# A change to a kernel

A Trainium2 kernel in raw Bass. Each change is traced through the code before it is run; then its result is given, and at the end why.

## The inputs

From the reference program:

~~~python
kernel_name = 'mk_decoder_postln_d1_seqx_r8_0944d7'
~~~

The reference program's inputs, by name, type and shape:

~~~text
x: float32 [4, 256, 256]
ctx_1024: float32 [4, 256, 128]
L0_attn_wq: float32 [256, 256]
L0_attn_bq: float32 [256]
L0_attn_wk: float32 [256, 256]
L0_attn_bk: float32 [256]
L0_attn_wv: float32 [256, 256]
L0_attn_bv: float32 [256]
L0_attn_wg: float32 [256, 256]
L0_attn_bg: float32 [256]
L0_attn_wo: float32 [256, 256]
L0_attn_bo: float32 [256]
L0_attn_gn_w: float32 [256]
L0_attn_gn_b: float32 [256]
L0_attn_gamma: float32 [16]
L0_xattn_in_proj_w: float32 [256, 128]
L0_xattn_conv_w: float32 [256, 4]
L0_xattn_conv_b: float32 [256]
L0_xattn_x_proj_w: float32 [40, 256]
L0_xattn_dt_proj_w: float32 [256, 8]
L0_xattn_dt_proj_b: float32 [256]
L0_xattn_A_log: float32 [256, 16]
L0_xattn_D: float32 [256]
L0_ffn_Wg: float32 [8, 256]
L0_ffn_W1: float32 [896, 256]
L0_ffn_W2: float32 [256, 896]
L0_ffn_W3: float32 [896, 256]
L0_ffn_A1: float32 [8, 32, 256]
L0_ffn_B1: float32 [8, 896, 32]
L0_ffn_A2: float32 [8, 32, 896]
L0_ffn_B2: float32 [8, 256, 32]
L0_ffn_A3: float32 [8, 32, 256]
L0_ffn_B3: float32 [8, 896, 32]
~~~

## The kernel

This version passes the check below. Parts that the changes do not touch are left out, as marked.

~~~python
import concourse.bass as bass
from concourse import mybir
from contextlib import ExitStack
B, S, H = 4, 256, 256
P = 128
NT, NH2 = S // P, H // P
HEADS, DH = 16, 16
GH = P // DH
DI, DS, DR, DC = 256, 16, 8, 4
E, R, F = 8, 32, 896
FM = F // P
EPS = 1e-5
NR = 2 * E + 2
UN = 2
UNITS = 2 * DS // UN
RING = 4
SKEW = 16
MASKS = 16 * (P // SKEW + 2)
CONSTS = 18 + E
VEC = {}
_at = 0
for _n, _w in (("bq", 2), ("bk", 2), ("bg", 2), ("gnw", 2), ("gnb", 2), ("cw", 2 * DC), ("cb", 2),
               ("dtb", 2), ("D", 2), ("alog", 2 * DS)):
    VEC[_n] = (_at, _at + _w)
    _at += _w
NVEC = _at
FFW = {}
_at = 0
for _n, _w in (("A1", 2 * 256), ("A3", 2 * 256), ("A2", FM * 256), ("W2", FM * H), ("B2", 2 * H)):
    FFW[_n] = (_at, _at + _w)
    _at += _w
NFFW = _at
SPLIT = ("W1", "W3", "B1", "B3")
BLOCK = F // 2
BLOCKS = len(SPLIT) * 2 * F // BLOCK
PER_W = 2 * F // BLOCK
FF_PIECES = [("W1",), ("W3",), ("B3",), ("A1", "A3"), ("A2",), ("W2",), ("B2",)]
PER = dict(
    x_in=16, xn_in=16, ctx_in=16, bc_out=16, b_in0=64, b_in1=64, c_in0=64, c_in1=64, y_out=16,
    gen_filled=21,
    conv_in=3, conv_step=6, conv_tanh=1, u_ready=1, dbl_ready=1, dt_parts=4, dt_exp=1, dt_log=1, dt_step=4,
# ... lines 42 to 48 stand in the diff
    xl_ready=1, am_ready=4, amh_ready=4, aml_ready=2, aml_pool=2,
    th_ready=14, s_ready=14, q3_ready=14, xs_ready=7, xsum_ready=7, xs_used=14,
    a2_ready=3, down_done=1, r3_ready=8, r3_pow=1, y_ready=2,
)
GIVEN = ("xs_used", "xsum_ready", "r3_ready", "a2_ready", "xs_ready", "s_ready", "q3_ready", "y_out")
READ = dict(IN=("conv_in", 3), Q=("q_ready", 2), K=("k_ready", 2), V=("v_ready", 4), DBL=("dbl_ready", 1),
            KN=("kd_ready", 1), DT=("dt_parts", 4), GATE=("gate_lin", 2), KV=("kv_ready", 1))
FIRST = ("IN", "Q", "DBL", "DT", "K", "V", "KN", "GATE", "KV")
LATER = ("IN", "Q", "DBL", "DT", "K", "V", "KN", "GATE", "KV")
GEN_END = [("sc_ready", i + 1) for i in range(8)] + [("gn_step", 6), ("gn_step", 9), ("r1_ready", 1), ("zT_ready", 1)]
G_SC = len(LATER)
(G_MEAN, G_VAR, G_OUT, G_Z) = range(G_SC + 8, G_SC + 12)
def order(b):
    return FIRST if b == 0 else LATER
MAIN = [(0, 0), (1, 0), (0, 1), (1, 1), (2, 0), (3, 0), (2, 1), (3, 1), (4, 0), (5, 0), (4, 1), (5, 1), (6, 0), (6, 1)]
XF = [("xl_ready", 1), ("lg_ready", 1), ("rtT_ready", 1), ("mk_ready", 1), ("mk_ready", 2), ("rw_ready", 1)] + [("q3_ready", n + 1) for n in range(len(MAIN))]
X_X2, X_LG, X_RT, X_MK, X_MD, X_RW, X_MAIN = range(7)
XF_BANK = [1, 0, 2, 0, 2, 0] + [(m + 1) % 2 for m, _ in MAIN]
XF_BANK_LAST = [1, 0, 2, 0, 2, 2] + [(m + 1) % 2 for m, _ in MAIN]
def xf_bank(fb, i):
    return (XF_BANK_LAST if fb == B - 1 else XF_BANK)[i]
HIGH_DVE = {1: (1, 0), 2: (1, 1), 3: (1, 2), 4: (1, 3)}
HIGH_ACT = {5: (3, 0), 6: (3, 1), 7: (3, 2), 8: (3, 3), 9: (2, 0), 10: (2, 1), 11: (2, 2), 12: (2, 3)}
LOW_POOL = {0: (0, 2), 1: (0, 3), 2: (1, 0), 3: (1, 1), 4: (1, 2), 5: (1, 3),
            8: (3, 0), 9: (3, 1), 10: (3, 2), 11: (3, 3), 12: (2, 0)}
HIGH_SEM = {0: ("dve_high", 0), 1: ("dve_high", PER_W), 2: ("act_high", PER_W), 3: ("act_high", 0)}
SCANS = [[0], [1], [2], [3, 4], [5], [6], [7], [8, 9], [10], [11, 12], [13, 14], [15], [], []]
SUMS = [[], [0], [1], [2], [3], [4, 5], [6], [7], [8], [9, 10], [11], [12], [13, 14], [15]]
DOWNS = {9: (0,), 10: (1, 2), 11: (3,), 12: (4,)}
DOWNS_LAST = {9: (0,), 10: (1,), 11: (2,)}
def downs(nb):
    return DOWNS if nb is not None else DOWNS_LAST
# ... lines 81 to 88 left out
def decoder_layer(nc, x, xT, ctxT, vec, rows, gamma, wattn, wssm, wdt, wroute, wff, wsp, out):
# ... lines 90 to 94 left out
    with ExitStack() as ctx:
        def sb(name, *shape, dtype=f32):
            return ctx.enter_context(nc.sbuf_tensor(name, list(shape), dtype))
# ... lines 98 to 131 left out
        dmask = sb("dmask", P, HEADS, P)
        qdec = sb("qdec", P, 2, P)
        ctx_sb = sb("ctx_sb", P, S)
        xpad = sb("xpad", P, 2, S + DC - 1)
        cv = sb("cv", P, 2, S)
        u = sb("u", P, 2, S)
        dbl = sb("dbl", DR + 2 * DS, S)
        yT = sb("yT", P, 2, S)
        dt_abs = yT
        dt_w = sb("dt_w", P, 2, S)
        dt_ln = dt_abs
        delta = dt_w
        du = cv
        brow = sb("brow", P, 2, UN, S)
        crow = sb("crow", P, 2, UN, S)
        decay = sb("decay", P, 2, UN, S)
        bT = sb("bT", P, NT, DS)
        ring = sb("ring", P, RING, UN, S)
        dt_pos = ring[:, 3]
        dt_e = ring[:, 1]
        cth = ring[:, 1]
        zT = yT
        xT_sb = sb("xT_sb", P, 2, S)
        xn_sb = sb("xn_sb", P, NT, H)
        q_sb = sb("q_sb", P, 2, S)
        qm = sb("qm", P, 2, 2, S)
        parity = sb("parity", P, 2)
        qd = sb("qd", P, 2, P)
        kT = sb("kT", P, 2, S)
        fth = sb("fth", P, 2, S)
        glin = fth
        gth = sb("gth", P, 2, S)
# ... lines 164 to 170 stand in the diff
        geps = sb("geps", P, 2, 2)
        gdev = sb("gdev", P, 2)
        gavg = sb("gavg", P, 2, 2)
        gsq = sb("gsq", P, 2)
        gvar = sb("gvar", P, 2)
        grs = sb("grs", P, 2)
        gscale = sb("gscale", P, 2)
        gms = sb("gms", P, 2)
        gshift = sb("gshift", P, 2)
        rlin = kT
        ro = rlin
        xb = xn_sb
        r1 = dt_w
        st = sb("st", P, NT, 6)
        ve = sb("ve", P, NT)
        mv = sb("mv", P, NT, 2)
        rs = sb("rs", P, NT)
        nm = sb("nm", P, NT)
        x1 = q_sb
        zth = rlin
        zs = zth
        r2 = r1
        x2 = sb("x2", P, NT, H)
        first_r1 = x2
        x2s = sb("x2s", P, 2, 2, S, dtype=f32r)
        lg = sb("lg", P, NT, E)
        le = sb("le", P, NT, E)
        pr = sb("pr", P, NT, E)
        eq = sb("eq", P, NT, E)
        mk1 = sb("mk1", P, NT, E)
        rt = sb("rt", P, NT, NR)
        mk0, md, ratio_high, ratio_low = rt[:, :, 0:E], rt[:, :, E:2 * E], rt[:, :, 2 * E], rt[:, :, 2 * E + 1]
        share = sb("share", P, NT)
        ratio = sb("ratio", P, NT)
        rtT = sb("rtT", NR, S, dtype=f32r)
        spreadw = sb("spreadw", NR, 5, P, dtype=f32r)
        t1 = sb("t1", P, NT)
        t2 = sb("t2", P, NT)
        top = sb("top", P, NT, 2)
        keep = sb("keep", P, NT, H)
        powrow = keep[0:HEADS, 0]
        xsum = sb("xsum", P, 2, S)
        work = sb("work", P, 14 * S)
        raw = [work[:, i * 2 * F:(i + 1) * 2 * F] for i in range(2)]
        b3_raw = [ap.rearrange("p k t -> p (k t)") for ap in (keep[:], xsum[:], cv[:], u[:])]
        spread_raw = work[0:NR, 4 * 2 * S:4 * 2 * S + 5 * P]
        tiles = lambda i, n: work[:, 2 * S * i:2 * S * (i + n)]
        xs = tiles(0, 2).rearrange("p (n t) -> p n t", n=4)
        a2m = tiles(2, 2).rearrange("p (k n t) -> p k n t", k=2, n=2)
        am_full = tiles(0, 4).rearrange("p (k n t) -> p k n t", k=4, n=2)
        mkT = tiles(4, 2).rearrange("p (k n t) -> p k n t", k=2, n=2)
        fq = tiles(6, 1).rearrange("p (n t) -> p n t", n=2)
        ratioT = sb("ratioT", P, S)
        am = sb("am", P, 2, 4, 2, S, dtype=f32r)
# ... lines 225 to 231 stand in the diff
        ve3 = sb("ve3", P, NT)
        mv3 = sb("mv3", P, NT, 2)
        rs3 = sb("rs3", P, NT)
        yo = keep
        gen = [ps(f"gen{i}", P, 512) for i in range(2)]
        xf = [ps(f"xf{i}", P, 2, S) for i in range(2)]
        a2p = [ps(f"a2p{i}", P, 2, S) for i in range(2)]
        ret = ps("ret", P, 2, S)
        acc = ps("acc", P, 2, S)
        xf.append(acc)
        duT, bT_ps = a2p[0], a2p[1]
        drives = [xf[0], xf[1], a2p[1]]
        dub = [brow[:, 0], brow[:, 1], crow[:, 0], crow[:, 1]]
        first_c = am[:].bitcast(f32).rearrange("p a k n t -> p (a k n) t")
        wflat = wsplit[:].rearrange("p q w t f -> p q w (t f)")
        sem = {n: ctx.enter_context(nc.semaphore(n)) for n in PER}
        for n in ("w_vec", "w_rows", "w_gamma", "w_attn", "w_ssm", "w_dt", "w_route", "w_ff", "pow_out", "mask_in",
                  "pool_const", "dve_const", "act_const", "pow_step", "spread_const", "w_raw0", "w_raw1", "w_rawb", "act_high", "dve_high", "w_low", "dve_low", "c_first0", "c_first1",
                  "bT_filled", "bT_ready", "duT_filled", "dub_ready"):
            sem[n] = ctx.enter_context(nc.semaphore(n))
        block = ctx.enter_context(nc.Block())
        def raw_block(w, c):
            return b3_raw[c][:, 0:BLOCK] if w == 3 else raw[w % 2][:, c * BLOCK:(c + 1) * BLOCK]
        def gen_at(b, i):
            return i % 2 if b == 0 or i < G_SC + 8 else 0
        def decay_of(b, i):
            return v3(gen[1][:], S) if b > 0 and i in BANKED else decay[:, SLOT.get(i, i % 2) if b > 0 else i % 2]
        def need(eng, name, b, n):
            value = b * PER[name] + n
            if value > 0:
                eng.wait_ge(sem[name], value + (name in GIVEN))
        def need_out(eng, b, units):
# ... lines 264 to 354 left out
        def _(pool):
# ... lines 356 to 372 left out
            pool.memset(vpad[:], 0.0).then_inc(pc, 1)
# ... lines 374 to 401 left out
            def decayed_queries(b):
# ... lines 403 to 406 left out
                pool.tensor_tensor(qd[:], q_sb[:, :, P:], qdec[:], ALU.mult).then_inc(sem["qd_ready"], 1)
            def bias(b):
                need(pool, "xn_in", b, 16)
                pool.tensor_tensor(xb[:], xn_sb[:], bo_row.unsqueeze(1).broadcast_to([P, NT, H]), ALU.add
                                   ).then_inc(sem["xb_ready"], 1)
# ... lines 412 to 427 left out
            def gated(b):
                need(pool, "ro_lin", b, 2)
                need(pool, "gate_ready", b, 1)
                pool.tensor_tensor(ro[:], rlin[:], gate[:], ALU.mult).then_inc(sem["ro_ready"], 1)
            def first(b, nb):
# ... lines 433 to 436 left out
                for i in range(UNITS):
                    first_times_c(b, i)
                    if i == 6:
                        root(b, gvar, grs, "gn_step", 9, "gn_pow")
# ... lines 441 to 446 left out
            def stage(b, fb, nb):
# ... lines 448 to 450 left out
                    need(pool, "dt_step", b, 4)
                    pool.tensor_tensor(du[:], delta[:], u[:], ALU.mult).then_inc(sem["du_ready"], 1)
                    drive_unit(b, 0)
                    drive_unit(b, 1)
                    decayed_queries(b)
                need(pool, "am_ready", fb, 4)
                pool.tensor_tensor(mkT[:, 1], mkT[:, 0], mkT[:, 1], ALU.add).then_inc(sem["mk1_ready"], 1)
                for i in (2, 3):
                    need(pool, "amh_ready", fb, i + 1)
                    slot = AM_ORDER[i]
                    pool.tensor_tensor(am[:, 1, slot], am_full[:, slot], am[:, 0, slot], ALU.subtract
                                       ).then_inc(sem["aml_pool"], 1)
                for n, (m, k) in enumerate(MAIN):
                    if b is not None:
                        if n == 7:
                            root(b, gvar, grs, "gn_step", 9, "gn_pow")
                        if n == 8:
                            gated(b)
                        if n == 11:
                            root(b, ve, rs, "r1_ready", 7, "r1_pow")
                        for i in SCANS[n]:
                            if i + 2 < UNITS:
                                drive_unit(b, i + 2)
                        if n == 3:
                            bias(b)
                    if k == 1:
                        if m == 0:
                            need(pool, "rw_ready", fb, 1)
                        need(pool, "q3_ready", fb, n + 1)
                        need(pool, "xs_used", fb, max(n - 3, 0))
                        need(pool, "xsum_ready", fb, MAIN[n - 4][0] + 1 if n >= 4 else 0)
                        pool.tensor_tensor(xs[:, n % 4], fq[:, m % 2], ratioT[:], ALU.mult).then_inc(sem["xs_ready"], 1)
# ... lines 483 to 489 stand in the diff
                        for i in SCANS[n][1:]:
                            times_c(b, i)
                    if b is not None and n == 13:
                        root(b, ve, rs, "r2_ready", 9, "r2_pow")
                if b is None:
                    root(fb, ve3, rs3, "r3_ready", 8, "r3_pow")
            pool.wait_ge(pc, CONSTS)
            batches(pool, first, stage)
        @block.scalar
        def _(act):
            act.wait_ge(sem["w_vec"], 16)
            act.activation(nega[:], v_("alog").rearrange("p (j n) -> p j n", j=2), ACT.Exp).then_inc(sem["act_const"], 1)
            act.wait_ge(sem["dve_const"], 3)
            act.wait_ge(sem["pool_const"], 1)
            def decays(b, i):
                j, c = i % 2, i // 2
                if i == 0:
                    need(act, "dt_step", b, 4)
                to = decay_of(b, i)
                if b == 0 or i not in BANKED:
                    need(act, "state_ready", b, {9: 4, 12: 5, 14: 10}.get(i, max(i - 1, 0)) if b > 0 else max(i - 1, 0))
                elif i == BANKED[0]:
                    need(act, "sc_ready", b, 7)
                    act.activation(to[:, :, 0:1], mhalf[:].unsqueeze(2), ACT.Copy, scale=0.0)
                else:
                    need(act, "state_ready", b, max(k for k in BANKED if k < i) + 1)
                for n in range(UN):
                    s_ = c * UN + n
                    act.activation(to[:, n, 1:], delta[:, j, 1:], ACT.Exp, scale=nega[:, j, s_:s_ + 1]
                                   ).then_inc(sem["decay_ready"], 1)
            def bank(b, name):
                i = G_Z if name == "Z" else order(b).index(name)
# ... lines 522 to 533 left out
            def queries(b):
                g = bank(b, "Q")
                need(act, "qd_ready", b, 0)
# ... lines 537 to 619 left out
            def norm_lin(b):
                need(act, "gn_step", b, 12)
                for t in range(2):
                    act.activation(rlin[:, t], ret[:, t], ACT.Identity, bias=gshift[:, t:t + 1],
                                   scale=gscale[:, t:t + 1]).then_inc(sem["ro_lin"], 1)
# ... lines 625 to 753 left out
        def _(pe):
            def mm(o, l, r, **kw):
                return pe.matmul(o, l, r, skip_group_check=True, **kw)
# ... lines 757 to 783 left out
            def project(b, name, w):
                g = gen_bank(b, name, S)
                for t in range(2):
                    for k in range(2):
                        last = mm(g[:, t], w[:, k, t * P:(t + 1) * P], xT_sb[:, k], start=(k == 0), stop=(k == 1))
                last.then_inc(sem["gen_filled"], 1)
            def context(b):
                need(pe, "ctx_in", b, 16)
                g = gen_bank(b, "IN", S)
                for j in range(2):
                    last = mm(g[:, j], w_in[:, j * P:(j + 1) * P], ctx_sb[:], start=True, stop=True)
                last.then_inc(sem["gen_filled"], 1)
            def low_rank(b):
                g = gen_bank(b, "DBL", S)
                need(pe, "u_ready", b, 1)
                for j in range(2):
                    last = mm(g[0:DR + 2 * DS, 0], w_xp[:, j], u[:, j], start=(j == 0), stop=(j == 1))
                last.then_inc(sem["gen_filled"], 1)
            def rates(b):
                need(pe, "u_ready", b, 1)
                for t in range(NT):
                    for j in range(2):
                        last = mm(bT_ps[:, 0, t * DS:(t + 1) * DS], u[:, j, t * P:(t + 1) * P], w_xp[:, j, DR:DR + DS],
# ... lines 807 to 826 left out
            def step_size(b):
                g = gen_bank(b, "DT", S)
                need(pe, "dbl_ready", b, 1)
                for j in range(2):
                    last = mm(g[:, j], wdt_sb[:, j * P:(j + 1) * P], dbl[0:DR, :], start=True, stop=True)
                last.then_inc(sem["gen_filled"], 1)
            def token_values(b):
                g = gen_bank(b, "V", H)
                for t in range(NT):
                    for k in range(2):
                        last = mm(g[:, t], xT_sb[:, k, t * P:(t + 1) * P], wv[:, k], start=(k == 0), stop=(k == 1))
# ... lines 838 to 844 left out
            def chunk_state(b):
# ... lines 846 to 848 left out
                for t in range(2):
                    for p_ in range(2):
                        last = mm(g[:, t], kd[:, t * P:(t + 1) * P], vpad[:, 0, p_, t * P:(t + 1) * P],
                                  start=(p_ == 0), stop=(p_ == 1))
                last.then_inc(sem["gen_filled"], 1)
            def flip_add(cols, src, first, last):
                for t in range(NT):
                    done = mm(acc[:, t, cols], src[:, t * P:(t + 1) * P], ident[:], is_transpose=True,
# ... lines 857 to 871 left out
            def base(fb, n):
# ... lines 873 to 878 left out
                for half in range(2):
                    for t in range(2):
                        for i, (wp, xp) in enumerate(PARTS):
                            mm(xf[XF_BANK[X_MAIN + n]][:, half], wsplit[:, wp, half, t, m * P:(m + 1) * P], x2s[:, xp, t],
                               start=(half == 0 and t == 0 and i == 0), stop=False)
            def hidden(fb, n, based):
# ... lines 885 to 891 left out
                for half in range(2):
# ... lines 893 to 899 left out
                    for t in range(2):
                        for wp, xp in PARTS:
                            last = mm(o[:, half], wsplit[:, wp, 2 + half, t, fs_], am[:, xp, 2 * half + k, t], start=False,
                                      stop=(t == 1 and wp == 1))
                last.then_inc(sem["xf_filled"], 1)
            def shrink(fb, n):
                m, k = MAIN[n]
                if k == 0:
                    need(pe, "q3_ready", fb, n + 1)
                else:
                    need(pe, "xs_ready", fb, m + 1)
                if n == 0:
                    need(pe, "am_ready", fb, 4)
                for t in range(2):
                    last = mm(a2p[k][:, t], A2[:, m, t * P:(t + 1) * P], xs[:, n % 4], start=(m == 0 and t == 0),
                              stop=(m == FM - 1))
                last.then_inc(sem["xs_used"], 1)
            def down(fb, m):
                need(pe, "xsum_ready", fb, m + 1)
                for t in range(NT):
                    mm(ret[:, t], xsums[m][:, t * P:(t + 1) * P], W2[:, m], start=(m == 0 and t == 0), stop=False)
            def spread_rows(fb, i):
                xf_free(fb, i)
                for t in range(1 if i == X_RW else 2):
                    last = mm(xf[xf_bank(fb, i)][:, t], spreadw[:, 2 * (i - X_MK) + t], rtT[:], start=True, stop=True)
                last.then_inc(sem["xf_filled"], 1)
            def scores(b, r):
                t = r // 2
                if r == 0:
                    need(pe, "k_ready", b, 2)
                need(pe, "qm_ready", b, t + 1)
                for k in range(2):
                    gen_free(b, G_SC + 2 * r + k)
                for chunk in range(2):
                    cs = slice(chunk * P, (chunk + 1) * P)
                    for k in range(2):
                        i, w = 2 * r + k, 2 * (r % 2) + k
                        rows = slice(32 * w, 32 * w + 32)
                        done = mm(gen[(G_SC + i) % 2][:, chunk * S:(chunk + 1) * S].rearrange("p (a i) -> p a i", a=2),
# ... lines 939 to 965 stand in the diff
                need(pe, "r2_ready", b, 1)
                g = v3(gen[gen_at(b, G_Z)][:], H)
                for t in range(NT):
                    for j in range(2):
                        last = pe.transpose(g[:, t, j * P:(j + 1) * P], zs[:, j, t * P:(t + 1) * P], ident[:])
                last.then_inc(sem["gen_filled"], 1)
            def group_mean(b):
                gen_free(b, G_MEAN)
                need(pe, "gn_step", b, 5)
                mm(gen[gen_at(b, G_MEAN)][:, 0:4], headavg[:], gmv[:].rearrange("p t s -> p (t s)"), start=True, stop=True
                   ).then_inc(sem["gen_filled"], 1)
            def group_var(b):
                gen_free(b, G_VAR)
                need(pe, "gn_step", b, 8)
                mm(gen[gen_at(b, G_VAR)][:, 0:2], headavg[:], gsq[:], start=True, stop=True).then_inc(sem["gen_filled"], 1)
            def attention_out(b):
                gen_free(b, G_OUT)
                need(pe, "ro_ready", b, 1)
                g = v3(gen[gen_at(b, G_OUT)][:], H)
                for t in range(NT):
                    for k in range(2):
                        last = mm(g[:, t], ro[:, k, t * P:(t + 1) * P], wo[:, k], start=(k == 0), stop=(k == 1))
                last.then_inc(sem["gen_filled"], 1)
            def expert_inputs(half, w):
                for t in range(2):
                    for k in range(2):
                        last = mm(a2p[half][:, t], w[:, k, t * P:(t + 1) * P], x2T[:, k], start=(k == 0), stop=(k == 1))
                last.then_inc(sem["a_filled"], 1)
            def first(b, nb):
                pe.wait_ge(sem["w_ssm"], 16)
                context(b)
                pe.wait_ge(sem["w_attn"], 16)
                need(pe, "x_in", b, 16)
                project(b, "Q", wq)
                low_rank(b)
                rates(b)
                pe.wait_ge(sem["w_dt"], 16)
                step_size(b)
                project(b, "K", wk)
                token_values(b)
                pe.wait_ge(sem["pool_const"], CONSTS)
                token_keys(b)
                project(b, "GATE", wg)
                flip_inputs(b)
                drive(b, 0)
                drive(b, 1)
                chunk_state(b)
# ... lines 1013 to 1020 stand in the diff
                        drive(b, 2)
                        start_y(b, None)
                    else:
                        add_states(b, i - 1)
                    if i == 5:
                        group_mean(b)
                    if i == 6:
                        group_var(b)
                    if i == 9:
                        attention_out(b)
                    if i == 14:
                        token_z(b)
                context(nb)
                add_states(b, UNITS - 1)
                need(pe, "x_in", nb, 16)
                project(nb, "Q", wq)
                seam(b, None, None)
                low_rank(nb)
            def flip_x2(fb):
                xf_free(fb, X_X2)
                need(pe, "x2_ready", fb, 2)
                o = xf[XF_BANK[X_X2]]
                for t in range(NT):
                    for k in range(2):
                        last = pe.transpose(o[:, k, t * P:(t + 1) * P], x2[:, t, k * P:(k + 1) * P], ident[:])
                last.then_inc(sem["xf_filled"], 1)
            def logits(fb):
                xf_free(fb, X_LG)
                need(pe, "x2T_ready", fb, 1)
                pe.wait_ge(sem["w_route"], 16)
                for t in range(NT):
                    for k in range(2):
                        last = mm(xf[XF_BANK[X_LG]][:, 0, t * E:(t + 1) * E], x2T[:, k, t * P:(t + 1) * P], wroute_sb[:, k],
                                  start=(k == 0), stop=(k == 1))
                last.then_inc(sem["xf_filled"], 1)
            def end_sum(fb):
                need(pe, "a2_ready", fb, 3)
                for t in range(NT):
                    for k in range(2):
                        last = mm(ret[:, t], a2m[:, 0, k, t * P:(t + 1) * P], B2[:, k], start=False, stop=(k == 1))
                last.then_inc(sem["down_done"], 1)
            def seam(b, fb, nb):
# ... lines 1063 to 1066 left out
                if fb is not None:
                    for m in range(sum(len(ms) for ms in downs(nb).values()), FM - (nb is not None)):
# ... lines 1069 to 1081 left out
                    need(pe, "state_ready", b, UNITS)
                expert_inputs(0, A1)
                if nb is not None:
                    low_rank(nb)
                    if fb is not None:
                        end_sum(fb)
            def later(b, fb):
                if b is not None:
                    step_size(b)
                expert_inputs(1, A3)
                xf_free(fb, X_RT)
                need(pe, "rt_step", fb, 16)
                for n in range(NT):
                    last = mm(xf[XF_BANK[X_RT]][0:NR, 0, n * P:(n + 1) * P], rt[:, n], ident[:], start=True, stop=True)
                last.then_inc(sem["xf_filled"], 1)
                base(fb, 0)
                need(pe, "rtT_ready", fb, 1)
                spread_rows(fb, X_MK)
                spread_rows(fb, X_MD)
                if b is not None:
                    project(b, "K", wk)
                    token_values(b)
                    token_keys(b)
                else:
                    base(fb, 1)
                spread_rows(fb, X_RW)
                if b is not None:
                    project(b, "GATE", wg)
                    chunk_state(b)
                    scores(b, 0)
            def stage(b, fb, nb):
                later(b, fb)
# ... lines 1114 to 1121 stand in the diff
                    if n >= LAG:
                        shrink(fb, n - LAG + (n == len(MAIN) - 1))
                        if b is None and MAIN[n - LAG][1] == 1:
                            if MAIN[n - LAG][0] == 0:
                                need(pe, "rw_ready", fb, 1)
                                need(pe, "r3_ready", fb, 0)
                            down(fb, MAIN[n - LAG][0])
                    if b is not None:
                        if n == len(MAIN) - 1:
                            token_z(b)
                        if n == 0:
                            start_y(b, fb)
                        else:
                            for i in SUMS[n]:
                                add_states(b, i)
                        if n == 5:
                            group_mean(b)
                        if n == 6:
                            group_var(b)
                        if n == 9:
                            attention_out(b)
                            need(pe, "ro_lin", b, 2)
                        for m in downs(nb).get(n, ()):
                            down(fb, m)
                shrink(fb, len(MAIN) - 1)
                if b is not None:
                    seam(b, fb, nb)
                else:
                    down(fb, FM - 1)
                    end_sum(fb)
            batches(pe, first, stage)
        @block.vector
        def _(dve):
# ... lines 1155 to 1189 left out
            def token_values(b):
                g = bank(b, "V", H)
                pairs = lambda ap: ap.rearrange("p (w a d) -> p w a d", a=2, d=DH)
                for t in range(NT):
                    for p_ in range(2):
                        dve.tensor_tensor(pairs(vpad[:, t, p_])[:, :, p_], pairs(g[:, t])[:, :, p_],
                                          pairs(bv_row)[:, :, p_], ALU.add).then_inc(sem["v_ready"], 1)
# ... lines 1197 to 1203 left out
                step_sum(b)
            def step_small(b):
                need(dve, "dt_exp", b, 1)
                dve.tensor_scalar(dt_w[:], dt_e, 1.0, -1.0, ALU.add, ALU.add).then_inc(sem["dt_step"], 1)
                need(dve, "dt_step", b, 1)
                dve.tensor_tensor(dt_w[:], dt_e, dt_w[:], ALU.subtract).then_inc(sem["dt_step"], 1)
            def step_sum(b):
                need(dve, "dt_step", b, 2)
                need(dve, "dt_log", b, 1)
                dve.tensor_tensor(dt_w[:], dt_w[:], dt_ln[:], ALU.add).then_inc(sem["dt_step"], 1)
                need(dve, "dt_step", b, 3)
                need(dve, "dt_parts", b, 4)
                dve.tensor_tensor(delta[:], dt_w[:], dt_pos[:], ALU.add).then_inc(sem["dt_step"], 1)
            def chunk_state(b):
                g = bank(b, "KV", P)
                dve.tensor_tensor(kv[:], g[:, 0:2], headblk[:].unsqueeze(1).broadcast_to([P, 2, P]), ALU.mult
                                  ).then_inc(sem["kv_ready"], 1)
            def gate_silu(b):
                need(dve, "gate_tanh", b, 1)
                dve.scalar_tensor_tensor(gate[:], gth[:], 1.0, glin[:], ALU.add, ALU.mult).then_inc(sem["gate_ready"], 1)
            def scan(b, i):
                flat = lambda ap: ap.rearrange("p n t -> p (n t)")
                need(dve, "decay_ready", b, UN * (MADE.index(i) + 1))
                need(dve, "drive_ready", b, i + 1)
                unit = flat(ring[:, i % RING])
                dve.tensor_tensor_scan(unit, flat(decay_of(b, i)), unit, 0.0,
                                       ALU.mult, ALU.add).then_inc(sem["state_ready"], 1)
            def times_c(b, i):
                j, c = i % 2, i // 2
                need(dve, f"c_in{c % 2}", b - 1, 16 * (c // 2 + 1))
                need(dve, "state_ready", b, i + 1)
                unit = ring[:, i % RING]
# ... lines 1236 to 1243 stand in the diff
            def masked_inputs(fb, which):
                for i in which:
                    slot = AM_ORDER[i]
                    need(dve, "mk_ready", fb, slot % 2 + 1)
                    dve.tensor_tensor(am_full[:, slot], a2p[slot // 2][:], mkT[:, slot % 2], ALU.mult
                                      ).then_inc(sem["am_ready"], 1)
            def norm_stats(b, src, st_, mv_, ve_, ready, n):
                need(dve, ready, b, n)
                for t in range(NT):
                    dve.bn_stats(st_[:, t], src[:, t]).then_inc(sem[ready], 1)
                need(dve, ready, b, n + 2)
                dve.memset(ve_[:], EPS).then_inc(sem[ready], 1)
                for t in range(NT):
                    dve.bn_aggr(mv_[:, t], st_[:, t]).then_inc(sem[ready], 1)
                need(dve, ready, b, n + 5)
                dve.tensor_tensor(ve_[:], mv_[:, :, 1], ve_[:], ALU.add).then_inc(sem[ready], 1)
            def norm_shift(b, mv_, rs_, nm_, pow_, done):
                need(dve, pow_, b, 1)
                dve.scalar_tensor_tensor(nm_[:], mv_[:, :, 0], -1.0, rs_[:], ALU.mult, ALU.mult).then_inc(sem[done], 1)
            def norm_apply(b, src, mv_, rs_, dst, pow_, done):
                need(dve, pow_, b, 1)
                for t in range(NT):
                    dve.tensor_scalar(dst[:, t], src[:, t], mv_[:, t, 0:1], rs_[:, t:t + 1], ALU.subtract, ALU.mult
                                      ).then_inc(sem[done], 1)
            def first_scan(b, i):
                flat = lambda ap: ap.rearrange("p n t -> p (n t)")
                need(dve, "decay_ready", b, UN * (i + 1))
                need(dve, "drive_ready", b, i + 1)
                if i >= RING:
                    need(dve, "y_part", b, i - RING + 2)
                dve.tensor_tensor_scan(flat(ring[:, i % RING]), flat(decay[:, i % 2]), flat(drives[i % 3][:]), 0.0,
                                       ALU.mult, ALU.add).then_inc(sem["state_ready"], 1)
# ... lines 1276 to 1326 left out
                route(b, 1)
            def end_sum(fb):
                need(dve, "down_done", fb, 1)
                need(dve, "keep_ready", fb, 1)
                for t in range(NT):
                    dve.scalar_tensor_tensor(r3[:, t], ret[:, t], share[:, t:t + 1], keep[:, t], ALU.mult, ALU.add
                                             ).then_inc(sem["r3_ready"], 1)
            def later(b, fb):
                if fb > 0:
                    end_sum(fb - 1)
                if b is not None:
                    step_small(b)
                if fb > 0:
                    norm_stats(fb - 1, r3, st3, mv3, ve3, "r3_ready", 2)
                if b is not None:
                    step_sum(b)
                if fb > 0:
                    norm_apply(fb - 1, r3, mv3, rs3, yo, "r3_pow", "y_ready")
                need(dve, "a_filled", fb, 2)
                dve.wait_ge(sem["w_low"], BLOCKS - PER_W + 1)
                masked_inputs(fb, (0, 1))
                if b is not None:
                    token_values(b)
                    token_keys(b)
                for i in range(2):
                    need(dve, "amh_ready", fb, i + 1)
                    slot = AM_ORDER[i]
                    dve.tensor_tensor(am[:, 1, slot], am_full[:, slot], am[:, 0, slot], ALU.subtract
                                      ).then_inc(sem["aml_ready"], 1)
                if b is not None:
                    chunk_state(b)
                masked_inputs(fb, (2, 3))
# ... lines 1359 to 1365 stand in the diff
                dve.memset(geps[:, :, 1], EPS).then_inc(sem["gn_step"], 1)
                for t in range(2):
                    dve.bn_aggr(gmv[:, t], gst[:, t]).then_inc(sem["gn_step"], 1)
            def group_mean(b):
                need(dve, "gen_filled", b, G_MEAN + 1)
                dve.tensor_tensor(gavg[:], gen[gen_at(b, G_MEAN)][:, 0:4].rearrange("p (t s) -> p t s", t=2), geps[:],
                                  ALU.add).then_inc(sem["gn_step"], 1)
                need(dve, "gn_step", b, 6)
                dve.tensor_tensor(gdev[:], gmv[:, :, 0], gavg[:, :, 0], ALU.subtract).then_inc(sem["gn_step"], 1)
                need(dve, "gn_step", b, 7)
                dve.tensor_tensor(gsq[:], gdev[:], gdev[:], ALU.mult).then_inc(sem["gn_step"], 1)
            def group_var(b):
                need(dve, "gen_filled", b, G_VAR + 1)
                dve.tensor_tensor(gvar[:], gen[gen_at(b, G_VAR)][:, 0:2], gavg[:, :, 1], ALU.add).then_inc(sem["gn_step"], 1)
            def group_scale(b):
                need(dve, "gn_pow", b, 1)
                dve.tensor_tensor(gscale[:], grs[:], v_("gnw"), ALU.mult).then_inc(sem["gn_step"], 1)
                need(dve, "gn_step", b, 10)
                dve.tensor_tensor(gms[:], gscale[:], gavg[:, :, 0], ALU.mult).then_inc(sem["gn_step"], 1)
                need(dve, "gn_step", b, 11)
                dve.tensor_tensor(gshift[:], v_("gnb"), gms[:], ALU.subtract).then_inc(sem["gn_step"], 1)
            def attended(b, r1):
                g = bank(b, G_OUT, H)
                need(dve, "xb_ready", b, 1)
                dve.tensor_tensor(r1[:], g, xb[:], ALU.add).then_inc(sem["r1_ready"], 1)
                norm_stats(b, r1, st, mv, ve, "r1_ready", 1)
            def z_gate(b):
                need(dve, "z_tanh", b, 1)
                dve.scalar_tensor_tensor(zs[:], zth[:], 1.0, x1[:], ALU.add, ALU.mult).then_inc(sem["r2_ready"], 1)
            def crossed(b):
                need(dve, "y_part", b, UNITS + 1)
                need(dve, "zT_ready", b, 1)
# ... lines 1398 to 1509 left out
                    did(dve.tensor_tensor(ratio_low, ratio[:], ratio_high, ALU.subtract))
                if part_ == 2:
                    did(dve.tensor_tensor(t1[:], top[:, :, 0], top[:, :, 1], ALU.add))
                    did(dve.reciprocal(t2[:], t1[:]))
                    did(dve.scalar_tensor_tensor(share[:], top[:, :, 0], 0.5, t2[:], ALU.mult, ALU.mult))
            batches(dve, first, stage)
def kernel(**inputs):
    import numpy as np
    import concourse.bacc as bacc
    from concourse import mybir
    from concourse.bass_utils import run_bass_kernel_spmd
    a = {k: np.asarray(v) for k, v in inputs.items()}
    g = lambda n: a["L0_" + n]
    def cols(m):
        m = m.reshape(m.shape[0], -1)
        return m.reshape(-1, P, m.shape[1]).transpose(1, 0, 2).reshape(P, -1)
    flatT = lambda m: m.reshape(-1, m.shape[-1]).T
    vecs = np.concatenate([cols(g(n)) for n in ("attn_bq", "attn_bk", "attn_bg", "attn_gn_w", "attn_gn_b", "xattn_conv_w",
                                                "xattn_conv_b", "xattn_dt_proj_b", "xattn_D", "xattn_A_log")], axis=1)
    rows = np.stack([g("attn_bv"), g("attn_bo")])
    wattn = np.concatenate([cols(g(n)) for n in ("attn_wq", "attn_wk", "attn_wv", "attn_wg", "attn_wo")], axis=1)
    wssm = np.concatenate([flatT(g("xattn_in_proj_w")), cols(flatT(g("xattn_x_proj_w")))], axis=1)
    lora = lambda m: m.transpose(0, 2, 1).reshape(E * R, -1)
    wff = np.concatenate([cols(m) for m in (
        flatT(g("ffn_A1")), flatT(g("ffn_A3")), flatT(g("ffn_A2")), flatT(g("ffn_W2")), lora(g("ffn_B2")))], axis=1)
    x = a["x"]
    arrays = {
        "x": x.reshape(B, NT, P, H).transpose(0, 2, 1, 3),
        "xT": x.transpose(0, 2, 1).reshape(B, 2, P, S).transpose(0, 2, 1, 3),
        "ctxT": a["ctx_1024"].transpose(0, 2, 1),
        "vec": vecs, "rows": rows, "gamma": g("attn_gamma").reshape(HEADS, 1), "wattn": wattn, "wssm": wssm,
        "wdt": flatT(g("xattn_dt_proj_w")), "wroute": cols(flatT(g("ffn_Wg"))), "wff": wff,
# ... lines 1542 to 1548 stand in the diff
    got = run_bass_kernel_spmd(nc, [arrays], core_ids=[0]).results[0]["out_y"]
    return got.transpose(0, 2, 1, 3).reshape(B, S, H)
~~~

## The check

Each version is built for the chip and then run in the instruction-level simulator with its race detector on. The run must end, and the outputs must be finite and agree with the reference within bounds. A version can fail by a data race, a semaphore race, a deadlock, NaN or inf, wrong values, a read of memory that it has not written, or a refusal by the build. The simulator fills memory that was never written with NaN and refuses most reads of bytes that still belong to an earlier tile.

## Change 1, to the kernel above

~~~diff
--- before.py
+++ after.py
@@ -42,7 +42,7 @@
     du_ready=1, decay_ready=2 * DS, drive_ready=UNITS, state_ready=UNITS, out_ready=UNITS, out_dve=UNITS - 4, out_pool=4,
     y_init=2, y_part=UNITS + 1, zT_ready=1,
     q_ready=2, qm_ready=2, qd_ready=1, k_ready=2, gate_lin=2, gate_tanh=1, gate_ready=1, v_ready=4, kd_ready=1,
-    kv_ready=1, sc_ready=8, av_done=4, gn_step=12, gn_pow=1, ro_lin=2, ro_ready=1, xb_ready=1,
+    kv_ready=1, sc_ready=8, av_done=2, gn_step=12, gn_pow=1, ro_lin=2, ro_ready=1, xb_ready=1,
     r1_ready=7, r1_pow=1, r1_shift=1, r2_shift=1, x1_ready=2, z_tanh=1, r2_ready=9, r2_pow=1, x2_ready=2, x2T_ready=2,
     lg_ready=1, lg_exp=1, rt_step=19,
     xf_filled=20, a_filled=2, rtT_ready=1, mk_ready=2, rw_ready=1, keep_ready=1, mk1_ready=1,
@@ -164,7 +164,7 @@
         gate = gth
         vpad = sb("vpad", P, NT, 2, H)
         kv = sb("kv", P, 2, P)
-        sc = sb("sc", P, 2, 4, P)
+        sc = sb("sc", P, 4, 4, P)
         kd = sc[:, 0, 0:2].rearrange("p a i -> p (a i)")
         gst = sb("gst", P, 2, 6)
         gmv = sb("gmv", P, 2, 2)
@@ -225,7 +225,7 @@
         fs = fth
         x2T = xsum
         xsums = [xsum[:, m] for m in range(2)]
-        xsums += [sc[:, s // 2, 2 * (s % 2):2 * (s % 2) + 2].rearrange("p h i -> p (h i)") for s in range(4)]
+        xsums += [sc[:, k, 0:2].rearrange("p h i -> p (h i)") for k in range(4)]
         xsums += [qd[:].rearrange("p t i -> p (t i)")]
         r3 = keep
         st3 = sb("st3", P, NT, 6)
@@ -483,7 +483,7 @@
                         early = MAIN.index((m, 0))
                         need(pool, "xs_ready", fb, m + 1)
                         if b is not None and m == 2:
-                            need(pool, "av_done", b, 4)
+                            need(pool, "av_done", b, 2)
                         pool.tensor_tensor(xsums[m], xs[:, early % 4], xs[:, n % 4], ALU.add
                                            ).then_inc(sem["xsum_ready"], 1)
                     if b is not None:
@@ -939,27 +939,26 @@
                                   kT[rows, t, cs], qm[rows, t, :, cs], start=True, stop=True)
                         if chunk == 1:
                             done.then_inc(sem["gen_filled"], 1)
-            def values(b, r):
-                t = r // 2
-                need(pe, "sc_ready", b, 2 * r + 2)
-                if r == 0:
+            def values(b, t):
+                need(pe, "sc_ready", b, 4 * t + 4)
+                if t == 0:
                     need(pe, "ro_lin", b, 0)
                     if b > 1:
                         need(pe, "r3_ready", b - 2, 2)
                     need(pe, "v_ready", b, 4)
+                else:
+                    need(pe, "kv_ready", b, 1)
+                    need(pe, "qd_ready", b, 1)
                 for chunk in range(2):
                     cs = slice(chunk * P, (chunk + 1) * P)
                     for p_ in range(2):
-                        for k in range(2):
-                            w = 2 * (r % 2) + k
+                        for w in range(4):
                             last = mm(ret[32 * w:32 * w + 32, t, cs],
-                                      vpad[:, chunk, p_, t * P + 32 * w:t * P + 32 * w + 32], sc[:, k, 2 * chunk + p_],
+                                      vpad[:, chunk, p_, t * P + 32 * w:t * P + 32 * w + 32], sc[:, w, 2 * chunk + p_],
                                       start=(t == 0 and chunk == 0 and p_ == 0), stop=(p_ == 1 and chunk == 0))
-                if r % 2 == 1:
-                    if r == 1:
-                        need(pe, "kv_ready", b, 1)
-                        need(pe, "qd_ready", b, 1)
-                    last = mm(ret[:, t, P:], kv[:, t], qd[:, t], start=False, stop=True)
+                if t == 1:
+                    for k in range(2):
+                        last = mm(ret[:, k, P:], kv[:, k], qd[:, k], start=False, stop=True)
                 last.then_inc(sem["av_done"], 1)
             def token_z(b):
                 gen_free(b, G_Z)
@@ -1013,8 +1012,8 @@
                 for i in range(UNITS):
                     if i > 0 and i + 2 < UNITS:
                         drive(b, i + 2)
-                    if 1 <= i <= 4:
-                        values(b, i - 1)
+                    if i in (2, 4):
+                        values(b, i // 2 - 1)
                     if i < 4:
                         scores(b, i)
                     if i == 0:
@@ -1114,8 +1113,8 @@
                 for n in range(len(MAIN)):
                     if n == len(MAIN) - 1:
                         shrink(fb, n - LAG)
-                    if b is not None and 1 <= n <= 4:
-                        values(b, n - 1)
+                    if b is not None and n in (2, 4):
+                        values(b, n // 2 - 1)
                     if b is not None and 1 <= n < 4:
                         scores(b, n)
                     hidden(fb, n, n == 0 or n == 1 and b is None)
@@ -1236,8 +1235,8 @@
                 dve.tensor_tensor(unit, unit, crow[:, c % 2], ALU.mult).then_inc(sem["out_dve"], 1)
             def decayed(b, i):
                 need(dve, "gen_filled", b, G_SC + i + 1)
-                need(dve, "av_done", b, i // 2)
-                dve.tensor_tensor(sc[:, i % 2].rearrange("p (c a) i -> p c a i", c=2),
+                need(dve, "av_done", b, i // 4)
+                dve.tensor_tensor(sc[:, i % 4].rearrange("p (c a) i -> p c a i", c=2),
                                   gen[(G_SC + i) % 2][:].rearrange("p (c a i) -> p c a i", c=2, a=2),
                                   dmask[:, 2 * i:2 * i + 2].unsqueeze(1).broadcast_to([P, 2, 2, P]),
                                   ALU.mult).then_inc(sem["sc_ready"], 1)
@@ -1359,7 +1358,7 @@
                 if b is not None:
                     gate_silu(b)
             def group_stats(b):
-                need(dve, "av_done", b, 4)
+                need(dve, "av_done", b, 2)
                 for t in range(2):
                     dve.bn_stats(gst[:, t], ret[:, t]).then_inc(sem["gn_step"], 1)
                 need(dve, "gn_step", b, 2)
@@ -1542,7 +1541,7 @@
         "wsp": np.stack([cols(m) for m in (flatT(g("ffn_W1")), flatT(g("ffn_W3")), lora(g("ffn_B1")), lora(g("ffn_B3")))]),
     }
     arrays = {"in_" + k: np.ascontiguousarray(v) for k, v in arrays.items()}
-    nc = bacc.Bacc("TRN2", target_bir_lowering=False, num_devices=1)
+    nc = bacc.Bacc("TRN2", target_bir_lowering=False, num_devices=1, dynamic_dma_scratch_size=2048)
     args = [nc.dram_tensor(k, v.shape, mybir.dt.from_np(v.dtype), kind="ExternalInput").ap() for k, v in arrays.items()]
     out = nc.dram_tensor("out_y", (B, P, NT, H), mybir.dt.float32, kind="ExternalOutput").ap()
     decoder_layer(nc, *args, out)
~~~

### Trace

1. The hunks in order.
   - `PER`: `av_done` goes from 4 to 2 per batch.
   - `sc` goes from `[P, 2, 4, P]` to `[P, 4, 4, P]`. `kd` stays `sc[:, 0, 0:2]`.
   - `xsums[2..5]` become `sc[:, k, 0:2]`, k = 0..3.
   - Pool, m == 2: the wait is now `av_done` 2.
   - PE `values(b, t)` replaces `values(b, r)`. It writes the `ret` bank, reads `vpad`, `sc`, `kv` and `qd`, and waits for `sc_ready` 4t+4.
   - PE `first`: values at i = 2, 4. PE `stage`: values at n = 2, 4.
   - DVE `decayed`: slot `i % 4`, wait `av_done` i//4.
   - DVE `group_stats`: `av_done` 2.
   - `Bacc(...)` gains `dynamic_dma_scratch_size=2048`.

2. Space. Old `sc` is 2·4·128·4 = 4096 bytes per partition and the new one is 8192, so growth is 4096 bytes. The Trainium skill, in the SBUF page, puts the descriptor carveout at 16 KiB out of 224 KiB. If the argument sizes that carveout, 2048 bytes frees 14336, more than 4096. Whether any Pool DMA needs more ring than that rests on left-out lines, and the skill gives no minimum ring size. The printed lines show no overflow, though a residual risk stays.

3. Slot mapping. `decayed(b, i)` writes slot i%4, with `(c a)` index 2c+a. `scores(b, r)` makes i = 2r+k, using rows of quadrant w = 2(r%2)+k and t = r//2. For i = 0: slot 0, w 0, t 0. For i = 3 (r=1, k=1): slot 3, w 3, t 0. For i = 5 (r=2, k=1): slot 1, w 1, t 1. For i = 7: slot 3, w 3, t 1. `values(b, t)` reads `sc[:, w, 2 * chunk + p_]` for w = 0..3. Slot equals w and t equals i//4 every time, so each quadrant multiplies its own head pair.

4. Does the first write of each quadrant still clear the bits, and only once? `ret` is `[P, 2, 256]` fp32 = 2048 bytes, one bank. With t=0, chunk=0, p_=0, the four w matmuls have start=True, each on its own 32-partition quadrant. The skill's PSUM page says the clear covers the bank times the quadrants written, so w=1 leaves quadrant 0 alone. p_=1 then adds. Chunk 1 p_=0 finds clear bits and overwrites, and p_=1 adds. At t=1, columns 256..511 have clear bits, so p_=0 overwrites and p_=1 adds. Nothing later uses start=True there before the statistics.

5. The `kv` matmuls now come after t == 1, for k = 0 and 1, onto `ret[:, k, P:]` with start=False. Those columns were written by chunk 1 of t=0 and t=1 in all four quadrants, so the bits are set and the product is added. Operands are `kv[:, k]` and `qd[:, k]`, the same pairs as before. Only the fp32 order relative to other columns changes, so the sums are unaffected.

6. Are `kv` and `qd` still intact when t=0's product reads them at n = 4 instead of n = 2? `kv` is written by DVE `chunk_state` of the batch; the next writer waits for the next batch's `gen_filled`, behind this matmul in the PE queue. `qd` is overwritten as `xsums[6]` by Pool at m = 6, after the m = 2 wait on `av_done`. Both readiness waits stand before the t=1 matmuls. Both operands are protected.

7. Semaphore counts. `values` increments `av_done` twice per batch, the new PER. Values for b=0: 1, 2; b=1: 3, 4; b=3: 7, 8. `decayed(0, 3)` has no wait (value 0), `decayed(0, 4)` waits 1, `decayed(1, 0)` waits 2, `decayed(3, 7)` waits 7. Pool and `group_stats` wait for 2b+2. `av_done` is not in `GIVEN`. All increments come from PE, where matmuls complete in program order, so the last one stands for all.

8. Can a slot be overwritten while being read? Slots 0..3 for i = 4..7 wait for `av_done` 2b+1, which comes with the last t=0 matmul. Next batch's i = 0..3 wait for 2b+2, all of the former batch. Closed by those waits.

9. Does the wait chain close on itself? PE in a stage: scores 0 in `later`; n=1 scores 1; n=2 values 0 then scores 2; n=3 scores 3; n=4 values 1. values 0 needs `sc_ready` 4, from scores 0 and 1. scores 2 needs the banks freed by i = 2, 3, already drained. scores 3 needs i = 4, 5 drained; i = 4 waits for values 0, which is earlier on PE. values 1 needs 8, after scores 3. The old code demanded `sc_ready` 4 at n=2 and 8 at n=4 too, and `decayed` 4 then waited for values at n=2. So no wait is tighter. `first` has the same order over i. The left-out DVE placement of `decayed` meets no new demand.

10. `ret` reuse. `values(b, 0)` keeps `ro_lin` b·2 and `r3_ready` (b-2)·8+3, but starts at n=2 rather than n=1. Between them PE writes no `ret`: `down` for live b begins at n=9, after `ro_lin` 2. The later start cannot expose anything.

11. `xsums[2..5]` in the wider tile. `sc[:, k, 0:2]` is `[P, 2, 128]`, flattened to 256 contiguous columns, as S needs. Pool's m=2 write (n=6) waits for `av_done` 2b+2, covering reads of all slots; m = 3, 4, 5 follow on Pool. Readers are `down(fb, 2..5)` on PE. Where a next batch follows, the next writers of those bytes are `kd` (slot 0) and `decayed` 0..3, which wait for `gen_filled` counts of the next batch. Those matmuls stand behind `down` m = 2..5, the last issued in `seam`. Order holds for slots 2 and 3 as for 0 and 1.

12. `kd` against `decayed(b, 0)`: `chunk_state` reads `kd` before scores 0 on PE, and `decayed` 0 waits for `gen_filled` of G_SC+1, so that read is finished. In the final stage (b None) Pool writes without an `av_done` wait, but it already met 2·3+2 = 8 in the stage before.

13. Weighing. No fault appears in mapping, bits, counts or order. The riskiest new access is `decayed(b, 4)` overwriting slot 0, closed by `need(dve, "av_done", b, i // 4)`. What remains is the smaller DMA scratch, whose users, if any, are not printed. The forecast is a pass.

Verdict before the run: it passes the check (chance of passing: 86 in 100).

### Result

The version passed the check. It also gave the right result on a Trainium2 chip.

## Why change 1 passed

A near version deadlocked:

~~~text
DeadlockException: Deadlock detected!
simulate(): machine quiescent with 20 timeline(s) still parked — deadlock:
  Core 0: PE waits for PL, PL waits for PE.
  Core 0: PE is stuck at I-2305 (Matmult, kernel.py:756): xs_ready (Sem174) is 4 and must be >= 5. PL I-431 (TensorTensor, kernel.py:482) would add 1, but comes 6 instructions after I-420, where PL is stuck; 24 more instructions would add to it.
  Core 0: PL is stu
~~~

From that version to this one:

~~~diff
--- before.py
+++ after.py
@@ -484,5 +484,5 @@
                         need(pool, "xs_ready", fb, m + 1)
                         if b is not None and m == 2:
-                            need(pool, "av_done", b, 4)
+                            need(pool, "av_done", b, 2)
                         pool.tensor_tensor(xsums[m], xs[:, early % 4], xs[:, n % 4], ALU.add
                                            ).then_inc(sem["xsum_ready"], 1)
~~~

The place most easily broken is the count on `av_done`. `values(b, t)` ends in one `last.then_inc(sem["av_done"], 1)` and is called twice per batch, so `PER` has `av_done=2`. `need` waits for `b * PER[name] + n`, so every constant n written for four increments had to change too.

The near version kept Pool's `need(pool, "av_done", b, 4)` before the m == 2 sum. In the stage with b = 1, fb = 0 it asks for 1·2 + 4 = 6, while PE can supply only 2·2 = 4 by the end of batch 1. The message fits. `xs_ready` is 4, which is one given plus m = 0, 1, 2. PE needs 5, which is m = 3 plus one given. Pool would add it at I-431, but is stuck earlier at I-420, likely this wait; its line is cut off. PE then never reaches the next batch's `values`. With `need(pool, "av_done", b, 2)` Pool asks for 4, the count after `values(1, 1)`.

Slot reuse is held by `need(dve, "av_done", b, i // 4)`. Slot 0 is rewritten at i = 4 only after `values(b, 0)`, whose last matmul carries the increment; the Trainium skill says matmuls complete in program order. The counting rule comes from the code, and the stall from the message.

The trace in hindsight. The forecast was right. Step 7 decided it: two increments per batch, with Pool and `group_stats` waiting for 2b+2. Step 6 leaves a gap: after batch 0 the next writer of `qd` is `decayed_queries(1)`, and the waits in `decayed_queries` before that write are left out. Step 6's claim on the next writer of `kv` and step 11's on `kd` also rest on helper or writer lines left out, as does step 9's on the banks being free. Step 2 left open whether the 2048-byte scratch suffices. The passing build, the simulator run and the chip run settle that for this kernel. The near version's stall confirms the count in step 7, since 4 is all that two batches supply.

To carry over. When the number of increments per batch on a counted semaphore changes, recompute every wait on it in every engine, as b times the new count plus n, and compare with what the producer has issued by then.
